# A change to a kernel

A Trainium2 kernel in raw Bass. Each change is traced through the code before it is run; then its result is given, and at the end why.

## The inputs

From the reference program:

~~~python
kernel_name = 'mk_gnn_preln_d1_gnn_r64_739004'
_drawn_inputs = setup_inputs
def setup_inputs(seed: int=0):
    np.random.seed(seed)
    _w = jnp.asarray
    def _rec_inputs():
        import jax
        import jax.numpy as jnp
        _gk = jax.random.key(seed)
        x = -0.000202 + 1 * jax.random.normal(jax.random.fold_in(_gk, 1), (100000, 128), jnp.float32)
        _s = jax.random.randint(jax.random.fold_in(_gk, 2), (25000,), 0, 100000, jnp.int32)
        _d = jax.random.randint(jax.random.fold_in(_gk, 3), (25000,), 0, 100000, jnp.int32)
        _loop = jnp.arange(100000, dtype=jnp.int32)
        src = jnp.concatenate([_s, _d, _loop])
        dst = jnp.concatenate([_d, _s, _loop])
        _o = jnp.argsort(dst, stable=True)
        src = src[_o]
        dst = dst[_o]
        return (x, src, dst)
    x, src, dst = _rec_inputs()
    def _L0_gnn_setup():
        import jax, jax.numpy as jnp
        import numpy as np
        N_NODES = 50000
        N_EDGES = 12500
        D_IN, D_HID, D_OUT = (128, 256, 128)
        key = jax.random.key(seed)
        ks = jax.random.split(key, 12)
        s = lambda k, fi, fo: jax.random.normal(k, (fi, fo), jnp.float32) * (1.0 / np.sqrt(fi))
        return {'features': jax.random.normal(ks[0], (N_NODES, D_IN), jnp.float32), 'ws0': s(ks[1], D_IN, D_HID), 'wn0': s(ks[2], D_IN, D_HID), 'b0': jnp.zeros((D_HID,), jnp.float32), 'ws1': s(ks[3], D_HID, D_HID), 'wn1': s(ks[4], D_HID, D_HID), 'b1': jnp.zeros((D_HID,), jnp.float32), 'ws2': s(ks[5], D_HID, D_OUT), 'wn2': s(ks[6], D_HID, D_OUT), 'b2': jnp.zeros((D_OUT,), jnp.float32), 'src': jax.random.randint(ks[7], (N_EDGES,), 0, N_NODES, jnp.int32), 'dst': jax.random.randint(ks[8], (N_EDGES,), 0, N_NODES, jnp.int32)}
    _L0_gnn_all = _L0_gnn_setup()
    _L0_gnn_in = {k: v for k, v in _L0_gnn_all.items() if k in ('ws0', 'wn0', 'b0', 'ws1', 'wn1', 'b1', 'ws2', 'wn2', 'b2')}
    del _L0_gnn_all
    return {'x': x, 'src': src, 'dst': dst, 'L0_gnn_ws0': _L0_gnn_in['ws0'], 'L0_gnn_wn0': _L0_gnn_in['wn0'], 'L0_gnn_b0': _L0_gnn_in['b0'], 'L0_gnn_ws1': _L0_gnn_in['ws1'], 'L0_gnn_wn1': _L0_gnn_in['wn1'], 'L0_gnn_b1': _L0_gnn_in['b1'], 'L0_gnn_ws2': _L0_gnn_in['ws2'], 'L0_gnn_wn2': _L0_gnn_in['wn2'], 'L0_gnn_b2': _L0_gnn_in['b2']}
def setup_inputs(seed=0):
    import zlib
    import numpy as np
    out = dict(_drawn_inputs(seed))
    spreads = {'L0_gnn_b0': (0.0, 0.1), 'L0_gnn_b1': (0.0, 0.1), 'L0_gnn_b2': (0.0, 0.1)}
    factors = {}
    for name, (base, spread) in spreads.items():
        noise = np.random.default_rng([zlib.crc32(name.encode()), seed]).standard_normal(out[name].shape)
        drawn = base * np.exp(spread * noise) if base else spread * noise
        out[name] = jnp.asarray(drawn.astype(out[name].dtype))
    for name, factor in factors.items():
        out[name] = (out[name] * factor).astype(out[name].dtype)
    return out
~~~

## The kernel

This version passes the check below. Parts that the changes do not touch are left out, as marked.

~~~python
import concourse.bass as bass
from concourse import mybir
from contextlib import ExitStack
FP32 = mybir.dt.float32
FP32R = mybir.dt.float32r
I32 = mybir.dt.int32
ALU = mybir.AluOpType
ACT = mybir.ActivationFunctionType
AX = mybir.AxisListType
P = 128
N_NODES = 100000
N_EDGES = 150000
D = 128
H = 256
PAIR = 2 * P
SLOTS = 4
PAIRS = -(-N_NODES // (PAIR * SLOTS)) * SLOTS
TILES = 2 * PAIRS
N_PAD = TILES * P
GROUP = 4 * P
GROUPS = N_PAD // GROUP
CHUNKS = 7
TP = TILES // CHUNKS
ROW = 120
ROWS = N_EDGES // ROW
WROWS = 3
WIN = WROWS * ROW
EP = 125
EW = N_EDGES // EP
SENTINEL = 1 << 20
EPS = 1e-5
NORM_SLOTS = 7
NORM_BEFORE_KEYS = 3
NORM_AFTER_KEYS = NORM_BEFORE_KEYS + P // 8
L1_SPLIT = 1
LAYER_MEM = 5 * CHUNKS * WIN
class Step:
    def __init__(self, use, slot, total, looped, slots):
        self.use, self.slot, self.total, self.looped, self.slots = use, slot, total, looped, slots
        self.n = use * slots + slot if not looped or slot else use * slots
        self.half = slot % 2
    def back(self, lag):
        at = self.slot - lag
        rounds = at // self.slots
        return Step(self.use + rounds if rounds else self.use, at % self.slots, self.total, self.looped, self.slots)
    def live(self):
        return self.looped or 0 <= self.n < self.total
    def has(self, earlier):
        return self.looped or self.n >= earlier
def peeled(step, first, last, total, slots=SLOTS):
    for n in range(first, last):
        step(Step(n // slots, n % slots, total, False, slots))
def looped(eng, step, first_use, last_use, total, slots=SLOTS):
    with eng.Fori(first_use, last_use) as i:
        for slot in range(slots):
            step(Step(i, slot, total, True, slots))
def pipeline(eng, step, total, lag, rounds=2, slots=SLOTS):
    assert lag < rounds * slots and total % slots == 0
    peeled(step, 0, rounds * slots, total, slots)
    looped(eng, step, rounds, total // slots, total, slots)
    peeled(step, total, total + lag, total, slots)
def build(nc, x, src, dst, ws0, wn0, b0, ws1, wn1, b1, ws2, wn2, b2, out):
    h0_dram = nc.dram_tensor("h0_rows", [N_PAD, D], FP32).ap()
    p_dram = nc.dram_tensor("p_rows", [N_PAD, H], FP32).ap()
    q_dram = nc.dram_tensor("q_rows", [N_PAD, H], FP32).ap()
    z_dram = nc.dram_tensor("z_rows", [N_PAD, D], FP32).ap()
    h0_sums = nc.dram_tensor("h0_sums", [N_PAD, D], FP32).ap()
    p_sums = nc.dram_tensor("p_sums", [N_PAD, H], FP32).ap()
    z_sums = nc.dram_tensor("z_sums", [N_PAD, D], FP32).ap()
    y_dram = nc.dram_tensor("y_rows", [N_PAD, D], FP32).ap()
    samples_dram = nc.dram_tensor("dst_samples", [EP, EW // ROW], FP32).ap()
    degree_dram = nc.dram_tensor("general_degrees", [N_PAD, 1], FP32).ap()
# ... lines 73 to 76 left out
    with ExitStack() as ctx:
        def sb(name, shape, dt=FP32):
            return ctx.enter_context(nc.sbuf_tensor(name, shape, dt))
        def sem(name):
            return ctx.enter_context(nc.semaphore(name))
        def sems(name, n=SLOTS):
            return [sem(f"{name}{i}") for i in range(n)]
# ... lines 84 to 93 left out
        b0_col = sb("b0_col", [P, 2])
        b1_rows = sb("b1_rows", [P, H])
        b2_rows = sb("b2_rows", [P, D])
        slot_index = sb("slot_index", [P, TILES], I32)
# ... lines 98 to 104 left out
        taken = [0]
        def part(a, b):
            at = taken[0]
            taken[0] += a * b
            assert taken[0] <= LAYER_MEM
            return layer_mem[:, at:at + a * b].rearrange("p (a b) -> p a b", a=a)
# ... lines 111 to 130 left out
        nodes_in = sb("nodes_in", [TP, CHUNKS])
        top8 = sb("top8", [TP, CHUNKS, 8])
        keys = sb("keys", [TP, CHUNKS, P])
        keys_t = sb("keys_t", [P, TILES])
        empty_t = sb("empty_t", [P, TILES])
        key_i = sb("key_i", [P, TILES], I32)
        node_i = sb("node_i", [P, TILES], I32)
        faults = sb("faults", [P, 8])
        fault_sum = sb("fault_sum", [P, 1])
        loaded_rows = [sb(f"loaded_rows{i}", [P, 2 * H]) for i in range(SLOTS)]
        stored_rows = [sb(f"stored_rows{i}", [P, 2 * H]) for i in range(SLOTS)]
        norm_rows = [t[:, :].rearrange("p (j f) -> p j f", j=4) for t in (loaded_rows + stored_rows)[:NORM_SLOTS]]
        stats = [sb(f"stats{i}", [P, 4, 6]) for i in range(NORM_SLOTS)]
        moments = [sb(f"moments{i}", [P, 4, 2]) for i in range(NORM_SLOTS)]
        std = [sb(f"std{i}", [P, 4]) for i in range(NORM_SLOTS)]
        rstd = [sb(f"rstd{i}", [P, 4]) for i in range(NORM_SLOTS)]
        shift = [sb(f"shift{i}", [P, 4]) for i in range(NORM_SLOTS)]
        own = [t[:, :].rearrange("p (j f) -> p j f", j=2) for t in loaded_rows]
        nbr = [part(2, H) for i in range(SLOTS)]
        nbr_hi = [sb(f"nbr_hi{i}", [P, 2, H], FP32R) for i in range(2)]
        nbr_lo = [sb(f"nbr_lo{i}", [P, 2, H], FP32R) for i in range(2)]
        gather_at = [sb(f"gather_at{i}", [P, 2], I32) for i in range(SLOTS)]
        select = [sb(f"select{i}", [P, 2, P], FP32R) for i in range(2)]
        degree = [sb(f"degree{i}", [P, 2]) for i in range(2)]
        own_scaled = [part(2, D) for i in range(2)]
        agg = [part(2, H) for i in range(2)]
        cat_hi = [sb(f"cat_hi{i}", [P, 2, PAIR], FP32R) for i in range(2)]
        cat_lo = [sb(f"cat_lo{i}", [P, 2, PAIR], FP32R) for i in range(2)]
        h1 = [part(2, PAIR) for i in range(2)]
        hid_hi = [sb(f"hid_hi{i}", [P, 2, PAIR], FP32R) for i in range(2)]
        hid_lo = [sb(f"hid_lo{i}", [P, 2, PAIR], FP32R) for i in range(2)]
        p_out = [t[:, :].rearrange("p (j f) -> p j f", j=2) for t in stored_rows]
        q_out = [part(2, H) for i in range(SLOTS)]
        q_rest = [part(2, H) for i in range(2)]
        z_out = [part(2, D) for i in range(SLOTS)]
        y_out = [part(2, D) for i in range(SLOTS)]
        x_in = [part(2, D) for i in range(SLOTS)]
        distance = [part(2, P) for i in range(2)]
        y_plus_sums = [part(2, D) for i in range(2)]
        x_plus_b2 = [part(2, D) for i in range(2)]
        src_all = win_src_mem[0:EP, 0:EW]
        ge_base = keys_t
        ge_taken = [0]
        def ge_part(rows, width):
            at = ge_taken[0]
            ge_taken[0] += width
            assert ge_taken[0] <= CHUNKS * WIN
            return wf_key_mem[0:rows, at:at + width]
        zero_rows = ge_part(P, 4 * H)
        ge_dst_b = ge_part(EP, EP)
        ge_same = ge_part(EP, EP)
        ge_before = ge_part(EP, EP)
        ge_mask = ge_part(EP, EP)
        ge_msg = ge_part(EP, H)
        ge_cur = ge_part(EP, H)
        ge_new = ge_part(EP, H)
        ge_src = sb("ge_src", [EP, 1], I32)
        ge_at = sb("ge_at", [EP, 1], I32)
        ge_put_at = sb("ge_put_at", [EP, 1], I32)
        ge_dst = sb("ge_dst", [EP, 1])
        ge_dup = sb("ge_dup", [EP, 1])
        ge_count = sb("ge_count", [EP, 1])
        ge_deg = sb("ge_deg", [EP, 1])
        ge_deg_new = sb("ge_deg_new", [EP, 1])
        ps = {k: [ctx.enter_context(nc.psum_tensor(f"ps_{k}{i}", [P, 512], FP32)) for i in range(2)]
              for k in ("agg", "turn", "hid", "out")}
        w_loaded, bias_loaded = sem("w_loaded"), sem("bias_loaded")
# ... lines 198 to 206 left out
        nbr_cleared = sem("nbr_cleared")
        x_loaded, stats_done, moments_ready = sems("x_loaded", NORM_SLOTS), sem("stats_done"), sem("moments_ready")
        std_ready, recip_done, norm_ready = sem("std_ready"), sem("recip_done"), sem("norm_ready")
        h0_ready, h0_stored = sem("h0_ready"), sems("h0_stored", NORM_SLOTS)
        class Layer:
            def __init__(self, n):
                self.own_loaded = sems(f"own_loaded_{n}_")
                self.index_copied = sem(f"index_copied_{n}")
                self.gathered = sems(f"gathered_{n}_")
                self.selected = sem(f"selected_{n}")
                if n == 1:
                    self.distance_made = sem("distance_made")
                self.summed = sem(f"summed_{n}")
                self.rows_ready = sem(f"rows_ready_{n}")
                self.stored = sems(f"stored_{n}_")
                if n < 2:
                    self.nbr_hi_ready = sem(f"nbr_hi_ready_{n}")
                    self.nbr_split = sem(f"nbr_split_{n}")
                    self.agg_ready = sem(f"agg_ready_{n}")
                    self.turned = sem(f"turned_{n}")
                    self.hi_ready = sem(f"turned_hi_ready_{n}")
                    self.lo_ready = sem(f"turned_lo_ready_{n}")
                    self.dense_done = sem(f"dense_done_{n}")
                if n == 0:
                    self.own_scaled = sem("own_scaled_done")
                    self.degree_done = sem("degree_done")
                    self.recip_done = sem("inv_degree_done")
                    self.scale_ready = sem("scale_ready")
                    self.hid_done = sem("hid_done")
                    self.h1_made = sem("h1_made")
                    self.h1_hi_ready = sem("h1_hi_ready")
                    self.h1_lo_ready = sem("h1_lo_ready")
                    self.p_ready = sem("p_ready")
                    self.q_rest_ready = sem("q_rest_ready")
                if n == 1:
                    self.z_ready = sem("z_ready")
                if n == 2:
                    self.x_loaded = sems("x_in_loaded")
                    self.y_added = sem("y_added")
        sp_may_load = sem("sp_may_load")
        pool_may_go = sem("pool_may_go")
        L0, L1, L2 = Layer(0), Layer(1), Layer(2)
        ge_loaded, ge_zeroed = sem("ge_loaded"), sem("ge_zeroed")
        ge_dve, ge_spread, ge_turned, ge_index = sem("ge_dve"), sem("ge_spread"), sem("ge_turned"), sem("ge_index")
        ge_fetched, ge_summed, ge_new_ready, ge_put = (
            sems("ge_fetched", 3), sem("ge_summed"), sem("ge_new_ready"), sems("ge_put", 3))
        ge_zero_made, ge_base_loaded, ge_index_set = sem("ge_zero_made"), sem("ge_base_loaded"), sem("ge_index_set")
        ge_cleared = sem("ge_cleared")
        ge_nodes_set = sem("ge_nodes_set")
        def pair_rows(table, s):
            return table[bass.ds(s.n * PAIR, PAIR), :].rearrange("(j p) f -> p j f", p=P)
        def group_rows(table, s):
            return table[bass.ds(s.n * GROUP, GROUP), :].rearrange("(p j) f -> p j f", p=P)
        def sum_bank(layer, s):
            return (ps["agg"] + ps["hid"])[s.half if layer is L0 else s.slot][:, :]
        def out_bank(j):
            return ps["out"][j][:, :]
        def all_stored(eng, stored, per_slot):
            for one in stored:
                eng.wait_ge(one, per_slot * 16)
        SLOT_USES = PAIRS // SLOTS
        GENERAL = [(h0_dram, h0_sums, D), (p_dram, p_sums, H), (z_dram, z_sums, D)]
        ZERO_ROWS = 4 * P
        block = ctx.enter_context(nc.Block())
        @block.sync
        def _(sp):
            sp.dma_start(dst_all[:, :], dst_flat).then_inc(dst_loaded, 16)
# ... lines 274 to 281 left out
            sp.dma_start(weights[:, W2:W2 + 2, D:2 * D], ws2.rearrange("(k p) n -> p k n", p=P)).then_inc(w_loaded, 16)
            for rows, b in ((b1_rows, b1), (b2_rows, b2)):
                sp.dma_start(rows[:, :], b.rearrange("(a n) -> a n", a=1).to_broadcast([P, b.shape[0]])
                             ).then_inc(bias_loaded, 16)
# ... lines 286 to 290 left out
            def load_x(s):
                if not s.live():
                    return
                if s.has(NORM_SLOTS):
                    sp.wait_ge(h0_stored[s.slot], s.use * 16)
                    sp.sem_inc(sp_may_load, 1)
                sp.dma_start(norm_rows[s.slot][:, :, :], group_rows(x, s)).then_inc(x_loaded[s.slot], 16)
            pipeline(sp, load_x, GROUPS, 0, slots=NORM_SLOTS)
            def general(pass_no):
                table, sums, width = GENERAL[pass_no]
                with sp.If(sp.value_load(general_flag[0:1, 0:1], min_val=0, max_val=1) != 0):
# ... lines 302 to 308 left out
                    with sp.Fori(0, GROUPS) as i:
                        sp.dma_start(sums[bass.ds(i * ZERO_ROWS, ZERO_ROWS), :]
                                     .rearrange("(p j) f -> p (j f)", p=P),
                                     zero_rows[:, 0:4 * width]).then_inc(ge_zeroed, 16)
# ... lines 313 to 320 left out
            def load_own(layer, table, width, s, freed):
                if not s.live():
                    return
                if s.has(SLOTS):
                    sp.wait_ge(freed, s.back(SLOTS).n + 1)
                    sp.sem_inc(sp_may_load, 1)
                sp.dma_start(own[s.slot][:, :, 0:width], pair_rows(table, s)).then_inc(layer.own_loaded[s.slot], 16)
# ... lines 328 to 330 left out
            pipeline(sp, lambda s: load_own(L0, h0_dram, D, s, L0.turned), PAIRS, 0)
            all_stored(sp, L0.stored, 2 * SLOT_USES)
            general(1)
            def layer1_transfers(s):
                load_own(L1, q_dram, H, s, L1.agg_ready)
                t = s.back(8)
                if t.live():
                    sp.wait_ge(L1.rows_ready, t.n + 1)
                    sp.sem_inc(sp_may_load, 1)
                    sp.dma_start(pair_rows(z_dram, t), z_out[t.slot][:, :, :]).then_inc(L1.stored[t.slot], 16)
                    sp.dma_start(pair_rows(y_dram, t), y_out[t.slot][:, :, :]).then_inc(L1.stored[t.slot], 16)
            pipeline(sp, layer1_transfers, PAIRS, 8, rounds=3)
            all_stored(sp, L1.stored, 2 * SLOT_USES)
            general(2)
            def layer2_loads(s):
                if s.live() and s.has(SLOTS):
                    sp.wait_ge(L2.rows_ready, s.back(SLOTS).n + 1)
                    sp.sem_inc(sp_may_load, 1)
                sp.dma_start(own[s.slot][:, :, 0:D], pair_rows(y_dram, s)).then_inc(L2.own_loaded[s.slot], 16)
                sp.dma_start(x_in[s.slot][:, :, :], pair_rows(x, s)).then_inc(L2.x_loaded[s.slot], 16)
            pipeline(sp, layer2_loads, PAIRS, 0)
            all_stored(sp, L2.stored, SLOT_USES)
        @block.gpsimd
        def _(pool):
# ... lines 355 to 362 left out
            for c in range(CHUNKS):
                for r in range(WROWS):
                    for rows, win in ((dst_rows, win_dst), (src_rows, win_src)):
                        pool.indirect_dma_start(win[:, c, r * ROW:(r + 1) * ROW], None, rows,
                                                bass.IndirectOffsetOnAxis(row_index[:, r, c:c + 1], axis=0),
                                                bounds_check=ROWS - 1, oob_is_err=False).then_inc(win_gathered, 16)
            limit = pool.alloc_register("last_row")
# ... lines 370 to 408 left out
            def gathers(layer, table, width):
                def gather(s):
                    if not s.live():
                        return
                    if s.has(SLOTS):
                        pool.wait_ge(L0.nbr_split if layer is L0 else layer.summed, s.back(SLOTS).n + 1)
                    pool.wait_ge(layer.index_copied, s.n + 1)
                    pool.sem_inc(pool_may_go, 1)
                    for j in range(2):
                        pool.indirect_dma_start(nbr[s.slot][:, j, 0:width], None, table,
                                                bass.IndirectOffsetOnAxis(gather_at[s.slot][:, j:j + 1], axis=0),
                                                bounds_check=last_row, oob_is_err=False
                                                ).then_inc(layer.gathered[s.slot], 16)
                def step(s):
# ... lines 423 to 426 left out
                    if t.live():
                        pool.wait_ge(L0.h1_hi_ready, t.n + 1)
                        if t.has(2):
                            pool.wait_ge(L0.dense_done, t.back(2).n + 1)
                        pool.sem_inc(pool_may_go, 1)
                        pool.tensor_tensor(hid_lo[t.half][:, :, :], h1[t.half][:, :, :],
# ... lines 433 to 438 left out
            def gather_pass(layer, pass_no):
                table, sums, width = GENERAL[pass_no]
                with pool.If(pool.value_load(general_flag[0:1, 0:1], min_val=0, max_val=1) != 0):
                    gathers(layer, sums, width)
                with pool.Else():
                    gathers(layer, table, width)
# ... lines 445 to 461 left out
        def _(act):
# ... lines 463 to 482 left out
            def nbr_hi_part(layer, s, tiles, width):
                if not s.live():
                    return
                act.wait_ge(layer.gathered[s.slot], (s.use + 1) * 32)
                if s.has(2):
                    act.wait_ge(layer.summed, s.back(2).n + 1)
                act.activation(nbr_hi[s.half][:, 0:tiles, 0:width], nbr[s.slot][:, 0:tiles, 0:width], ACT.Copy
                               ).then_inc(layer.nbr_hi_ready, 1)
            def layer0(first):
                nbr_hi_part(L0, first, 2, H)
                s = first.back(2)
                if s.live():
                    act.wait_ge(L0.own_loaded[s.slot], (s.use + 1) * 16)
                    act.wait_ge(L0.scale_ready, s.n + 1)
                    if s.has(2):
# ... lines 498 to 503 left out
                if t.live():
                    act.wait_ge(L0.dense_done, t.n + 1)
                    if t.has(SLOTS):
                        act.wait_ge(L0.stored[t.slot], t.use * 32)
                    for j in range(2):
                        last = act.activation(p_out[t.slot][:, j, :], out_bank(j)[:, 0:H], ACT.Copy)
                    last.then_inc(L0.p_ready, 1)
                t = first.back(3)
                if t.live():
# ... lines 513 to 518 left out
                if u.live():
                    act.wait_ge(L0.rows_ready, u.n + 1)
                    act.dma_start(pair_rows(p_dram, u), p_out[u.slot][:, :, :]).then_inc(L0.stored[u.slot], 16)
                    act.dma_start(pair_rows(q_dram, u), q_out[u.slot][:, :, :]).then_inc(L0.stored[u.slot], 16)
                t = first.back(4)
                if t.live():
# ... lines 525 to 533 left out
            def layer1(first):
# ... lines 535 to 549 left out
                if t.live():
                    act.wait_ge(L1.dense_done, t.n + 1)
                    if t.has(SLOTS):
                        act.wait_ge(L1.stored[t.slot], t.use * 32)
                    act.activation(z_out[t.slot][:, :, :],
                                   ps["out"][t.half][:, :].rearrange("p (j f) -> p j f", j=2)[:, :, 0:D],
                                   ACT.Copy).then_inc(L1.z_ready, 1)
                t = first.back(3)
                if t.live():
                    act.wait_ge(L1.turned, t.n + 1)
                    if t.has(2):
                        act.wait_ge(L1.dense_done, t.back(2).n + 1)
                    act.activation(hid_hi[t.half][:, :, :], ps["turn"][t.half][:, :].rearrange("p (k n) -> p k n", k=2),
                                   ACT.Relu).then_inc(L1.hi_ready, 1)
            pipeline(act, layer1, PAIRS, 5, rounds=3)
            def layer2(s):
                u = s.back(1)
                if u.live():
                    act.wait_ge(L2.rows_ready, u.n + 1)
                    act.dma_start(pair_rows(out, u), y_out[u.slot][:, :, :]).then_inc(L2.stored[u.slot], 16)
            pipeline(act, layer2, PAIRS, 1)
        @block.vector
        def _(dve):
# ... lines 573 to 584 left out
            def own_step(ins):
                done[0] += 1
                ins.then_inc(prep, 1)
                dve.wait_ge(prep, done[0])
# ... lines 589 to 606 left out
            def norm_step(s):
                if s.live():
                    dve.wait_ge(x_loaded[s.slot], (s.use + 1) * 16)
                    for j in range(4):
                        last = dve.bn_stats(stats[s.slot][:, j, :], norm_rows[s.slot][:, j, :])
# ... lines 612 to 624 left out
                if t.live():
                    dve.wait_ge(recip_done, t.n + 1)
                    dve.scalar_tensor_tensor(shift[t.slot][:, :], moments[t.slot][:, :, 0], -1.0, rstd[t.slot][:, :],
                                             op0=ALU.mult, op1=ALU.mult).then_inc(norm_ready, 1)
            peeled(norm_step, 0, 2 * NORM_SLOTS, GROUPS, NORM_SLOTS)
            looped(dve, norm_step, 2, NORM_BEFORE_KEYS, GROUPS, NORM_SLOTS)
# ... lines 631 to 649 left out
            own_step(dve.scalar_tensor_tensor(wf_key[:, :, :], wf_key[:, :, :], 1.0, wf_in[:, :, :],
                                              op0=ALU.add, op1=ALU.mult))
            own_step(dve.tensor_scalar(nodes_in[:, :], tile_base[:, :], -1.0, float(N_NODES), op0=ALU.mult, op1=ALU.add))
            own_step(dve.tensor_scalar(nodes_in[:, :], nodes_in[:, :], 0.0, float(P), op0=ALU.max, op1=ALU.min))
            own_step(dve.tensor_tensor(nodes_in[:, :], nodes_in[:, :], loop_count[:, :], ALU.not_equal))
# ... lines 655 to 658 left out
            with dve.Fori(NORM_BEFORE_KEYS, NORM_AFTER_KEYS) as i:
# ... lines 660 to 663 left out
                dve.wait_ge(prep, r * 2 + (picked + 1))
                dve.tensor_copy(keys[:, :, bass.ds(r * 8, 8)], top8[:, :, :])
                for c in range(CHUNKS):
                    last = dve.match_replace(wf_key[:, c, :], top8[:, c, :], wf_key[:, c, :], 0.0)
# ... lines 668 to 676 left out
            own_step(dve.tensor_copy(keys_t[:, 4 * TP:TILES], ps["turn"][1][:, 0:(CHUNKS - 4) * TP]))
            dve.tensor_scalar(key_i[:, :], keys_t[:, :], -1.0, None, op0=ALU.add)
            own_step(dve.tensor_scalar(empty_t[:, :], keys_t[:, :], 0.0, -float(SENTINEL), op0=ALU.is_equal,
                                       op1=ALU.mult))
            dve.tensor_scalar(slot_index[:, :], key_i[:, :], 7, None, op0=ALU.logical_shift_right)
            own_step(dve.tensor_scalar(node_i[:, :], key_i[:, :], P - 1, None, op0=ALU.bitwise_and))
            own_step(dve.tensor_tensor(slot_node[:, :], node_i[:, :], empty_t[:, :], ALU.add))
            dve.wait_ge(faults_summed, 1)
            own_step(dve.reduce_sum(fault_sum[:, :], ps["out"][0][:, 0:8], AX.X))
# ... lines 686 to 691 left out
            def general(pass_no):
                table, sums, width = GENERAL[pass_no]
                with dve.If(dve.value_load(general_flag[0:1, 0:1], min_val=0, max_val=1) != 0):
# ... lines 695 to 702 left out
                    with dve.Fori(0, EW) as i:
                        def mine(ins):
                            own[0] += 1
                            ins.then_inc(ge_dve, 1)
                            dve.wait_ge(ge_dve, i * steps + (first * steps + own[0]))
                        column = dst_all[:, bass.ds(i, 1)]
                        dve.tensor_copy(ge_src[:, :], src_all[:, bass.ds(i, 1)])
                        dve.tensor_copy(ge_at[:, :], column)
                        mine(dve.tensor_copy(ge_dst[:, :], column))
                        dve.tensor_scalar(ge_dst_b[:, :], iota_row[0:EP, 0:EP], 0.0, ge_dst[:, :], op0=ALU.mult,
                                          op1=ALU.add).then_inc(ge_spread, 1)
                        dve.wait_ge(ge_turned, i + (first + 1))
                        mine(dve.tensor_scalar(ge_same[:, :], ps["hid"][1][0:EP, 0:EP], ge_dst[:, :], None,
                                               op0=ALU.is_equal))
                        dve.reduce_sum(ge_count[:, :], ge_same[:, :], AX.X)
                        mine(dve.tensor_tensor(ge_mask[:, :], ge_same[:, :], ge_before[:, :], ALU.mult))
                        mine(dve.reduce_sum(ge_dup[:, :], ge_mask[:, :], AX.X))
                        mine(dve.tensor_scalar(ge_dup[:, :], ge_dup[:, :], 0.0, float(SENTINEL), op0=ALU.is_gt,
                                               op1=ALU.mult))
                        mine(dve.tensor_tensor(ge_put_at[:, :], ge_dst[:, :], ge_dup[:, :], ALU.add))
                        dve.sem_inc(ge_index, 1)
                        dve.wait_ge(ge_summed, i + (first + 1))
                        fetches = 3 if with_degree else 2
                        dve.wait_ge(ge_fetched[pass_no], i * (16 * fetches) + 16 * fetches)
                        if with_degree:
                            dve.tensor_tensor(ge_deg_new[:, :], ge_deg[:, :], ge_count[:, :], ALU.add)
                        dve.tensor_tensor(ge_new[:, 0:width], ps["hid"][0][0:EP, 0:width], ge_cur[:, 0:width],
                                          ALU.add).then_inc(ge_new_ready, 1)
                        puts = 2 if with_degree else 1
                        dve.wait_ge(ge_put[pass_no], i * (16 * puts) + 16 * puts)
                    if with_degree:
                        dve.wait_ge(ge_base_loaded, 16)
                        dve.wait_ge(ge_index_set, 1)
                        dve.tensor_scalar(base_degree[:, :], ge_base[:, :], 1.0, None, op0=ALU.max)
                        dve.tensor_scalar(slot_node[:, :], ge_base[:, :], 0.0, iota_col[:, :], op0=ALU.mult,
                                          op1=ALU.add).then_inc(ge_nodes_set, 1)
                        dve.wait_ge(ge_nodes_set, 1)
            def copies_index(layer, s):
                if not s.live():
                    return
                if s.has(SLOTS):
                    dve.wait_ge(layer.gathered[s.slot], s.use * 32)
                dve.tensor_copy(gather_at[s.slot][:, :], slot_index[:, bass.ds(s.n * 2, 2)]
                                ).then_inc(layer.index_copied, 1)
            def selects(layer, s):
                if not s.live():
                    return
                if s.has(2):
                    dve.wait_ge(layer.summed, s.back(2).n + 1)
                for j in range(2):
                    last = dve.tensor_scalar(select[s.half][:, j, :], iota_row[:, :],
                                             slot_node[:, bass.ds(s.n * 2 + j, 1)], None, op0=ALU.is_equal)
                last.then_inc(layer.selected, 1)
            def nbr_lo_part(layer, s, tiles, width):
                if not s.live():
                    return
                dve.wait_ge(layer.nbr_hi_ready, s.n + 1)
                if s.has(2):
                    dve.wait_ge(layer.summed, s.back(2).n + 1)
                dve.tensor_tensor(nbr_lo[s.half][:, 0:tiles, 0:width], nbr[s.slot][:, 0:tiles, 0:width],
                                  nbr_hi[s.half][:, 0:tiles, 0:width].bitcast(FP32), ALU.subtract
                                  ).then_inc(layer.nbr_split, 1)
            def means(layer, s, width, added):
                dve.wait_ge(layer.summed, s.n + 1)
                if s.has(2):
                    dve.wait_ge(layer.turned, s.back(2).n + 1)
                for j in range(2):
                    last = dve.scalar_tensor_tensor(agg[s.half][:, j, 0:width],
                                                    sum_bank(layer, s)[:, j * H:j * H + width],
                                                    inv_degree[:, bass.ds(s.n * 2 + j, 1)],
                                                    added[:, j, 0:width], op0=ALU.mult, op1=ALU.add)
                last.then_inc(layer.agg_ready, 1)
            general(0)
            def layer0(first):
                copies_index(L0, first)
                t = first.back(11)
                if t.live():
                    dve.wait_ge(L0.p_ready, t.n + 1)
                    if t.has(SLOTS):
                        dve.wait_ge(L0.stored[t.slot], t.use * 32)
                    if t.has(2):
                        dve.wait_ge(L0.rows_ready, t.back(2).n + 1)
                    for j in range(2):
                        last = dve.scalar_tensor_tensor(q_rest[t.half][:, j, :], p_out[t.slot][:, j, :],
                                                        self_scale[:, bass.ds(t.n * 2 + j, 1)], b1_rows[:, :],
                                                        op0=ALU.mult, op1=ALU.add)
                    last.then_inc(L0.q_rest_ready, 1)
                t = first.back(8)
                if t.live():
                    dve.wait_ge(L0.hi_ready, t.n + 1)
                    if t.has(2):
                        dve.wait_ge(L0.hid_done, t.back(2).n + 1)
                    dve.tensor_tensor(cat_lo[t.half][:, :, :], ps["turn"][t.half][:, :].rearrange("p (k n) -> p k n", k=2),
                                      cat_hi[t.half][:, :, :].bitcast(FP32), ALU.subtract).then_inc(L0.lo_ready, 1)
                selects(L0, first.back(4))
                t = first.back(11)
                if t.live():
                    dve.wait_ge(L0.q_rest_ready, t.n + 1)
                    for j in range(2):
                        last = dve.tensor_tensor(q_out[t.slot][:, j, :], out_bank(j)[:, H:2 * H],
                                                 q_rest[t.half][:, j, :], ALU.add)
                    last.then_inc(L0.rows_ready, 1)
                nbr_lo_part(L0, first.back(4), 2, H)
                s = first.back(5)
                if s.live():
                    dve.wait_ge(L0.summed, s.n + 1)
                    two = bass.ds(s.n * 2, 2)
                    counts = sum_bank(L0, s).rearrange("p (j f) -> p j f", j=2)[:, :, D]
                    dve.scalar_tensor_tensor(degree[s.half][:, :], counts, fast[:, :], base_degree[:, two],
                                             op0=ALU.mult, op1=ALU.add).then_inc(L0.degree_done, 1)
                t = s.back(4)
                if t.live():
                    dve.wait_ge(L0.h1_made, t.n + 1)
                    if t.has(2):
                        dve.wait_ge(L0.dense_done, t.back(2).n + 1)
                    dve.tensor_copy(hid_hi[t.half][:, :, :], h1[t.half][:, :, :]).then_inc(L0.h1_hi_ready, 1)
                if s.live():
                    dve.wait_ge(L0.degree_done, s.n + 1)
                    dve.reciprocal(inv_degree[:, two], degree[s.half][:, :]).then_inc(L0.recip_done, 1)
                if s.live():
                    dve.wait_ge(L0.recip_done, s.n + 1)
                    dve.tensor_scalar(self_scale[:, two], inv_degree[:, two], fast[:, :], None, op0=ALU.mult
                                      ).then_inc(L0.scale_ready, 1)
                t = s.back(1)
                if t.live():
                    dve.wait_ge(L0.own_scaled, t.n + 1)
                    means(L0, t, D, own_scaled[t.half])
            dve.wait_ge(nbr_cleared, 2 * SLOTS)
            dve.wait_ge(bias_loaded, 32)
            pipeline(dve, layer0, PAIRS, 11, rounds=4)
            general(1)
            def layer1(first):
                copies_index(L1, first)
                nbr_lo_part(L1, first.back(4), L1_SPLIT, H)
                s = first.back(5)
                t = s.back(2)
                if t.live():
                    dve.wait_ge(L1.hi_ready, t.n + 1)
                    if t.has(2):
                        dve.wait_ge(L1.dense_done, t.back(2).n + 1)
                    dve.scalar_tensor_tensor(hid_lo[t.half][:, :, :],
                                             ps["turn"][t.half][:, :].rearrange("p (k n) -> p k n", k=2), 0.0,
# ... lines 845 to 847 left out
                if t.live():
                    dve.wait_ge(L1.z_ready, t.n + 1)
                    if t.has(SLOTS):
                        dve.wait_ge(L1.stored[t.slot], t.use * 32)
                    for j in range(2):
                        last = dve.scalar_tensor_tensor(y_out[t.slot][:, j, :], z_out[t.slot][:, j, :],
                                                        self_scale[:, bass.ds(t.n * 2 + j, 1)],
                                                        ps["out"][t.half][:, j * H + D:(j + 1) * H],
                                                        op0=ALU.mult, op1=ALU.add)
                    last.then_inc(L1.rows_ready, 1)
                if s.live():
                    dve.wait_ge(L1.own_loaded[s.slot], (s.use + 1) * 16)
                    means(L1, s, H, own[s.slot])
            pipeline(dve, layer1, PAIRS, 9, rounds=4)
            general(2)
            def layer2(first):
# ... lines 864 to 866 left out
                if s.live():
                    dve.wait_ge(L2.own_loaded[s.slot], (s.use + 1) * 16)
                    dve.wait_ge(L2.summed, s.n + 1)
                    if s.has(2):
                        dve.wait_ge(L2.rows_ready, s.back(2).n + 1)
                    for j in range(2):
                        last = dve.scalar_tensor_tensor(y_plus_sums[s.half][:, j, :],
                                                        sum_bank(L2, s)[:, j * H:j * H + D],
                                                        inv_degree[:, bass.ds(s.n * 2 + j, 1)],
                                                        own[s.slot][:, j, 0:D], op0=ALU.mult, op1=ALU.add)
                    dve.wait_ge(L2.x_loaded[s.slot], (s.use + 1) * 16)
                    dve.tensor_tensor(x_plus_b2[s.half][:, :, :], x_in[s.slot][:, :, :],
                                      b2_rows[:, :].rearrange("p (a f) -> p a f", a=1).to_broadcast([P, 2, D]),
                                      ALU.add).then_inc(L2.y_added, 1)
                t = s.back(1)
                if t.live():
                    dve.wait_ge(L2.y_added, t.n + 1)
                    if t.has(SLOTS):
                        dve.wait_ge(L2.stored[t.slot], t.use * 16)
                    dve.tensor_tensor(y_out[t.slot][:, :, :], y_plus_sums[t.half][:, :, :], x_plus_b2[t.half][:, :, :],
                                      ALU.add).then_inc(L2.rows_ready, 1)
            pipeline(dve, layer2, PAIRS, 6, rounds=3)
        @block.tensor
        def _(pe):
# ... lines 891 to 915 left out
            def sums(layer, s, width, split):
# ... lines 917 to 920 left out
                if split < 2:
                    pe.wait_ge(layer.gathered[s.slot], (s.use + 1) * 32)
                pe.wait_ge(layer.selected, s.n + 1)
                banks = 2 if layer is L0 else SLOTS
                if s.has(banks):
                    pe.wait_ge(layer.y_added if layer is L2 else layer.agg_ready, s.back(banks).n + 1)
                for j in range(2):
                    o = sum_bank(layer, s)[:, j * H:j * H + width]
                    if j < split:
                        nc.tensor.matmul(o, select[s.half][:, j, :], nbr_hi[s.half][:, j, 0:width],
                                         start=True, stop=False)
                        last = nc.tensor.matmul(o, select[s.half][:, j, :], nbr_lo[s.half][:, j, 0:width],
                                                start=False, stop=True)
                    else:
                        last = nc.tensor.matmul(o, select[s.half][:, j, :].bitcast(FP32), nbr[s.slot][:, j, 0:width],
                                                start=True, stop=True)
                last.then_inc(layer.summed, 1)
            pe.wait_ge(w_ready, 1)
            pe.wait_ge(flag_set, 1)
            pe.wait_ge(nbr_cleared, 2 * SLOTS)
            general(0)
            def product(o, pairs):
                terms = [t for (a_hi, a_lo), (b_hi, b_lo) in pairs
                         for t in ((a_hi, b_hi), (a_hi, b_lo), (a_lo, b_hi))]
                for n, (a, b) in enumerate(terms):
                    ins = nc.tensor.matmul(o, a, b, start=n == 0, stop=n == len(terms) - 1)
                return ins
            def layer0(s):
                sums(L0, s, H, 2)
                t = s.back(5)
                if t.live():
                    pe.wait_ge(L0.h1_lo_ready, t.n + 1)
                    if t.has(1):
                        pe.wait_ge(L0.p_ready, t.back(1).n + 1)
                        pe.wait_ge(L0.rows_ready, t.back(1).n + 1)
                    for j in range(2):
                        nodes = slice(j * P, (j + 1) * P)
                        last = product(out_bank(j), [
                            ((hid_hi[t.half][:, m, nodes], hid_lo[t.half][:, m, nodes]),
                             tuple(w[:, W1 + 2 * m:W1 + 2 * m + 2, :].rearrange("p t n -> p (t n)") for w in (w_hi, w_lo)))
                            for m in range(2)])
                    last.then_inc(L0.dense_done, 1)
                t = s.back(2)
                if t.live():
                    pe.wait_ge(L0.agg_ready, t.n + 1)
                    pe.wait_ge(L0.own_loaded[t.slot], (t.use + 1) * 16)
                    if t.has(2):
                        pe.wait_ge(L0.lo_ready, t.back(2).n + 1)
                    for j in range(2):
                        for k, rows in enumerate((own[t.slot], agg[t.half])):
                            at = k * PAIR + j * P
                            last = nc.tensor.matmul(ps["turn"][t.half][:, at:at + P], rows[:, j, 0:D], ident[:, :],
                                                    is_transpose=True, start=True, stop=True)
                    last.then_inc(L0.turned, 1)
                t = s.back(3)
                if t.live():
                    pe.wait_ge(L0.lo_ready, t.n + 1)
                    if t.has(2):
                        pe.wait_ge(L0.h1_made, t.back(2).n + 1)
                    for m in range(2):
                        out_features = slice(m * P, (m + 1) * P)
                        last = product(ps["hid"][t.half][:, m * PAIR:(m + 1) * PAIR],
                                       [((w_hi[:, W0 + k, out_features], w_lo[:, W0 + k, out_features]),
                                         (cat_hi[t.half][:, k, :], cat_lo[t.half][:, k, :])) for k in range(2)])
                    last.then_inc(L0.hid_done, 1)
            pipeline(pe, layer0, PAIRS, 5)
            general(1)
            def layer1(s):
                sums(L1, s, H, L1_SPLIT)
                t = s.back(3)
                if t.live():
                    pe.wait_ge(L1.lo_ready, t.n + 1)
                    if t.has(2):
                        pe.wait_ge(L1.z_ready, t.back(2).n + 1)
                        pe.wait_ge(L1.rows_ready, t.back(2).n + 1)
                    for j in range(2):
                        o = ps["out"][t.half][:, j * H:(j + 1) * H]
                        nodes = slice(j * P, (j + 1) * P)
                        last = product(o, [((hid_hi[t.half][:, m, nodes], hid_lo[t.half][:, m, nodes]),
                                            (w_hi[:, W2 + m, :], w_lo[:, W2 + m, :])) for m in range(2)])
                    last.then_inc(L1.dense_done, 1)
                t = s.back(1)
                if t.live():
# ... lines 1004 to 1015 left out
INPUTS = ["x", "src", "dst", "L0_gnn_ws0", "L0_gnn_wn0", "L0_gnn_b0", "L0_gnn_ws1", "L0_gnn_wn1", "L0_gnn_b1",
          "L0_gnn_ws2", "L0_gnn_wn2", "L0_gnn_b2"]
def kernel(**inputs):
# ... lines 1019 to 1023 left out
    for name in INPUTS:
# ... lines 1025 to 1030 left out
        args.append(nc.dram_tensor(f"in_{name}", a.shape, mybir.dt.from_np(a.dtype), kind="ExternalInput").ap())
    out = nc.dram_tensor("out_rows", (N_PAD, D), FP32, kind="ExternalOutput").ap()
# ... lines 1033 to 1036 left out
~~~

## The check

Each version is built for the chip and then run in the instruction-level simulator with its race detector on. The run must end, and the outputs must be finite and agree with the reference within bounds. A version can fail by a data race, a semaphore race, a deadlock, NaN or inf, wrong values, a read of memory that it has not written, or a refusal by the build. The simulator fills memory that was never written with NaN and refuses most reads of bytes that still belong to an earlier tile.

## Change 1, to the kernel above

~~~diff
--- before.py
+++ after.py
@@ -161,7 +161,7 @@
         hid_lo = [sb(f"hid_lo{i}", [P, 2, PAIR], FP32R) for i in range(2)]
         p_out = [t[:, :].rearrange("p (j f) -> p j f", j=2) for t in stored_rows]
         q_out = [part(2, H) for i in range(SLOTS)]
-        q_rest = [part(2, H) for i in range(2)]
+        q_part = [part(2, H) for i in range(2)]
         z_out = [part(2, D) for i in range(SLOTS)]
         y_out = [part(2, D) for i in range(SLOTS)]
         x_in = [part(2, D) for i in range(SLOTS)]
@@ -237,7 +237,7 @@
                     self.h1_hi_ready = sem("h1_hi_ready")
                     self.h1_lo_ready = sem("h1_lo_ready")
                     self.p_ready = sem("p_ready")
-                    self.q_rest_ready = sem("q_rest_ready")
+                    self.q_part_ready = sem("q_part_ready")
                 if n == 1:
                     self.z_ready = sem("z_ready")
                 if n == 2:
@@ -777,16 +777,13 @@
                 copies_index(L0, first)
                 t = first.back(11)
                 if t.live():
-                    dve.wait_ge(L0.p_ready, t.n + 1)
-                    if t.has(SLOTS):
-                        dve.wait_ge(L0.stored[t.slot], t.use * 32)
+                    dve.wait_ge(L0.dense_done, t.n + 1)
                     if t.has(2):
                         dve.wait_ge(L0.rows_ready, t.back(2).n + 1)
                     for j in range(2):
-                        last = dve.scalar_tensor_tensor(q_rest[t.half][:, j, :], p_out[t.slot][:, j, :],
-                                                        self_scale[:, bass.ds(t.n * 2 + j, 1)], b1_rows[:, :],
-                                                        op0=ALU.mult, op1=ALU.add)
-                    last.then_inc(L0.q_rest_ready, 1)
+                        last = dve.tensor_tensor(q_part[t.half][:, j, :], out_bank(j)[:, H:2 * H], b1_rows[:, :],
+                                                 ALU.add)
+                    last.then_inc(L0.q_part_ready, 1)
                 t = first.back(8)
                 if t.live():
                     dve.wait_ge(L0.hi_ready, t.n + 1)
@@ -797,10 +794,14 @@
                 selects(L0, first.back(4))
                 t = first.back(11)
                 if t.live():
-                    dve.wait_ge(L0.q_rest_ready, t.n + 1)
+                    dve.wait_ge(L0.q_part_ready, t.n + 1)
+                    dve.wait_ge(L0.p_ready, t.n + 1)
+                    if t.has(SLOTS):
+                        dve.wait_ge(L0.stored[t.slot], t.use * 32)
                     for j in range(2):
-                        last = dve.tensor_tensor(q_out[t.slot][:, j, :], out_bank(j)[:, H:2 * H],
-                                                 q_rest[t.half][:, j, :], ALU.add)
+                        last = dve.scalar_tensor_tensor(q_out[t.slot][:, j, :], p_out[t.slot][:, j, :],
+                                                        self_scale[:, bass.ds(t.n * 2 + j, 1)], q_part[t.half][:, j, :],
+                                                        op0=ALU.mult, op1=ALU.add)
                     last.then_inc(L0.rows_ready, 1)
                 nbr_lo_part(L0, first.back(4), 2, H)
                 s = first.back(5)
@@ -952,7 +953,7 @@
                     pe.wait_ge(L0.h1_lo_ready, t.n + 1)
                     if t.has(1):
                         pe.wait_ge(L0.p_ready, t.back(1).n + 1)
-                        pe.wait_ge(L0.rows_ready, t.back(1).n + 1)
+                        pe.wait_ge(L0.q_part_ready, t.back(1).n + 1)
                     for j in range(2):
                         nodes = slice(j * P, (j + 1) * P)
                         last = product(out_bank(j), [
~~~

### Trace

1. The diff, hunk by hunk.
- Hunk 1 renames the SBUF buffers `q_rest` to `q_part`, still two `part(2, H)` pieces of `layer_mem`.
- Hunk 2 renames the semaphore `q_rest_ready` to `q_part_ready`.
- Hunk 3, first VectorE block of `layer0` (`t = first.back(11)`): the waits on `L0.p_ready` and `L0.stored[t.slot]` go, a wait on `L0.dense_done` comes, and the wait on `L0.rows_ready` of `t.back(2)` stays. The instruction now reads PSUM `out_bank(j)[:, H:2 * H]` and `b1_rows`, writes `q_part[t.half]`, and increments `q_part_ready`.
- Hunk 4, second VectorE block: it waits on `q_part_ready`, `p_ready` and `L0.stored[t.slot]`. It reads `p_out[t.slot]`, `self_scale` and `q_part[t.half]`, writes `q_out[t.slot]`, and increments `rows_ready`.
- Hunk 5, TensorE: before overwriting `out_bank(j)` it waits on `q_part_ready` of pair t-1 instead of `rows_ready`.

2. Sizes and names. N_NODES / (256 * 4) = 97.66, rounded up to 98, so PAIRS = 392 and pairs run from 0 to 391. The `part` calls keep their order and size, so no offset in `layer_mem` moves. Every printed use of `q_rest` and `q_rest_ready` is renamed by the diff. Parts of `layer0`, `step` and `sums` are left out, and nothing is assumed about them.

3. Values. Before: q_out = bank[H:2H] + (p_out * self_scale + b1). After: q_out = p_out * self_scale + (bank[H:2H] + b1). These are the same three terms in fp32 with a different order of addition, which changes only the last bits.

4. Legality of operands. The new `tensor_tensor` has one PSUM input, one SBUF input `b1_rows` of shape [128, 256], and an SBUF output [128, 256]. The Trainium skill, "PSUM — Partial Sum Buffer", allows a VectorE instruction at most one tensor input from PSUM, and this has one. The new `scalar_tensor_tensor` has two SBUF tensors and an SBUF pointer scalar of shape [128, 1], all starting at partition 0. Both are legal.

5. Can the two VectorE blocks race on `q_part`? For pair 0 the first block writes `q_part[0]` and raises `q_part_ready` to 1. The second block reads it after `dve.wait_ge(L0.q_part_ready, t.n + 1)`, value 1. For pair 200 the first block rewrites `q_part[0]`, last read by the second block of pair 198. `dve.wait_ge(L0.rows_ready, t.back(2).n + 1)` asks for 199, which that reader supplies. For pair 391 the value is 390, supplied by pair 389 on half 1. Both directions are closed.

6. Is `q_out[t.slot]` free when rewritten? Its reader is the store `act.dma_start(pair_rows(q_dram, u), q_out[u.slot]...)`, and each use of a slot adds 32 to `L0.stored[slot]`. Pair 4 (slot 0, use 1) waits for 32; pair 391 (slot 3, use 97) waits for 3104. The moved wait now sits directly before the write, with unchanged values.

7. Is `p_out[t.slot]` ready and still held? `dve.wait_ge(L0.p_ready, t.n + 1)` stands before the read in hunk 4. ScalarE rewrites the slot for pair t+4 only after `act.wait_ge(L0.stored[t.slot], t.use * 32)`. Those stores were issued after `act.wait_ge(L0.rows_ready, u.n + 1)`, which the new reader increments. The chain holds. `self_scale` for pair t is written six trips earlier on VectorE (`s = first.back(5)`); moving its read later in the same trip removes no ordering.

8. TensorE against the readers of `out_bank(j)`. `out_bank(j)` is `ps["out"][j]`, a [128, 512] fp32 tensor: 2048 bytes per partition, one whole bank, shared by all pairs. TensorE writes pair t after `p_ready >= t` (ScalarE finished pair t-1) and `q_part_ready >= t` (VectorE finished pair t-1). VectorE's PSUM read now lives in the block that increments `q_part_ready`, so hunk 5 names the right semaphore. For pair 1 both values are 1; for pair 391 both are 391. VectorE's read follows the write through `dve.wait_ge(L0.dense_done, t.n + 1)`. TensorE is ordered against both readers.

9. Are the two readers ordered against each other? ScalarE, for pair t:
`act.wait_ge(L0.dense_done, t.n + 1)`, then `act.activation(p_out[t.slot][:, j, :], out_bank(j)[:, 0:H], ACT.Copy)`.
VectorE, for the same pair:
`dve.wait_ge(L0.dense_done, t.n + 1)`, then `dve.tensor_tensor(q_part[t.half][:, j, :], out_bank(j)[:, H:2 * H], ...)`.
In the passing code VectorE's PSUM read came after `q_rest_ready`, whose producer came after `dve.wait_ge(L0.p_ready, t.n + 1)`, so ScalarE had left the bank. That wait has now moved behind the PSUM read.

10. Does any other wait supply the order? For pair 0, VectorE is at trip first = 11. Before the read it passes `copies_index`, waiting on `gathered[3] >= 64`, and `dense_done >= 1`; `t.has(2)` is false. Earlier trips wait on ScalarE semaphores for other pairs, such as `hi_ready` of `first.back(8)`, `nbr_hi_ready` of `first.back(4)` and `own_scaled` of `first.back(6)`. In trip 10 these concern pairs 2, 6 and 4. The lag of ScalarE's p_out block is set in lines left out, so whether one of these waits implies it cannot be read from the printed lines. A bound can be tested on `own_scaled`: it is produced at ScalarE's `first.back(2)`, so pair 4 comes from ScalarE trip 6, as does `nbr_hi_ready` of pair 6. `hi_ready` of pair 2 comes from the blocks at `first.back(3)` or `first.back(4)`, trip 5 or 6, placed after the p_out block. The p_out block of pair 0 needs `dense_done >= 1`, from TensorE trip 5, whose `sums` of pair 5 needs `selected` of pair 5, made in VectorE trip 9, and `nbr_hi` of pair 5 from ScalarE trip 5. So the p_out block of pair 0 can stand in ScalarE trip 6 or later.

11. That leaves a question: if the block stood in trip 6 ahead of the `hi_ready` producer, a VectorE wait in trip 10 could imply it. The store block `u`, printed between the `back(3)` and `back(4)` blocks, waits on `rows_ready`, and the pipeline lag is not printed. The only printed wait that names ScalarE's completion of the copy is `p_ready`, and VectorE meets `p_ready >= t + 1` only after its PSUM read. For pair 200 the wait `rows_ready >= 199` implies `p_ready >= 199`, and program order gives `p_ready >= 200`, both short of 201. On the printed lines, both engines are released by the same increment of `dense_done`.

12. Do disjoint columns help? ScalarE reads columns 0 to 255 and VectorE 256 to 511 of the same bank on all 128 partitions. The same skill page states that two engines on one bank and quadrant collide, reads against reads and disjoint columns included. Both loops go j = 0 then j = 1, so the overlap is likely.

13. Deadlock. TensorE now waits on an earlier VectorE event than before. VectorE's first block waits on `dense_done`, which `p_ready` already implied, and the moved waits come later in the trip with the same values. No new cycle forms, and each semaphore keeps one incrementing engine.

14. Weighing. Values, operands, SBUF hazards and progress all close. The open fault is the unordered ScalarE and VectorE access to `ps["out"][j]`, from pair 0 onward. The doubt is an implied order through unprinted lags. The forecast is a PSUM bank conflict reported as a data race.

Verdict before the run: it fails with a data race (chance of passing: 14 in 100).

### Result

The version failed with a data race.

~~~text
PsumBankConflict: PSUM bank conflict (core 0): Activation READ(ps_out0) and the earlier DVE READ(ps_out0) both use PSUM bank 6, partitions 0-31, and nothing orders them: the earlier instruction is DVE instruction #2322 and engine Activation is only synchronized with DVE instructions through #2309.
Prior Instruction I-3731 : DVE TensorTensor wait:S[dense_done_0]>=1 out=[dt.float32@layer_mem_set+6656:[[12600, 128], [1, 256]]] in=[dt.float32@ps_out0_set+256:[[512, 128], [1, 256]], dt.float32@b1_rows_set:[[256, 128], [1, 256]]] op=AluOpType.add 
Current Instruction I-2030 : ACT Activation wait:S[dense_done_0]>=1 out=[dt.float32@stored_rows0_set:[[512, 128], [1, 256]]] in=[dt.float32@ps_out0_set:[[512, 128], [1, 256]], 0, 1, 0] func=ActivationFunctionType.Copy 
~~~

## Trying a fix

Step 9 found it: DVE #2322 reads `ps_out0_set+256`, the Activation reads `ps_out0_set`, both behind `dense_done_0>=1`, and the Activation knows DVE only through #2309. The bank read needs `p_ready` first; at `q_part` this also covers `ps_out1`.

~~~diff
--- before.py
+++ after.py
@@ -778,5 +778,5 @@
                 t = first.back(11)
                 if t.live():
-                    dve.wait_ge(L0.dense_done, t.n + 1)
+                    dve.wait_ge(L0.p_ready, t.n + 1)
                     if t.has(2):
                         dve.wait_ge(L0.rows_ready, t.back(2).n + 1)
~~~

For pair t, `p_ready >= t + 1` follows both ScalarE reads, which follow `dense_done`, so VectorE enters either bank last. TensorE still waits on `p_ready` and `q_part_ready` before the next pair. The passing code had this wait at the same place, so no new cycle arises. The later `p_ready` wait is redundant but harmless, since every increment comes in order from ScalarE. A fault in a left-out line that needed the old `rows_ready` wait is the small remaining risk. Chance of passing: 93 in 100.

The patched version passed the check.

The run confirms that ordering VectorE's bank read behind ScalarE's copies clears the conflict, and that no further fault stops the check; the patched version was not run on a chip. The patch cures the fault. It gives up the overlap of the two readers on one pair, but keeps the change's reordered sum and the bank's release by `q_part_ready` instead of `rows_ready`.

## Why change 1 failed

The rule comes from the Trainium skill, "PSUM — Partial Sum Buffer": two engines on one bank and quadrant at once collide, reads against reads and disjoint columns included. In the passing kernel VectorE's PSUM read followed `q_rest_ready`, whose producer waited on `L0.p_ready`.

On a chip the harm comes when the reads overlap: the page reports `PSUM_COLLISION`, status 1004, and mostly wrong data for colliding readers (not run for this kernel).

The trace in hindsight. Step 9 decided it and holds: the `p_ready` wait had moved behind the PSUM read. Step 12, which also holds, supplied the rule for disjoint columns.

Step 10 rested on left-out lines: the producers of `own_scaled` and `hi_ready`, and the wait for `nbr_hi` inside `sums` (its `selected` wait is printed). Its bound "trip 6 or later" does not follow from printed lines. Step 11 built its question on that bound.

The failing run settles the doubt of steps 10, 11 and 14 for pair 0: no unprinted lag orders the two reads.

To carry over. When a change moves a PSUM read to an earlier block or swaps its wait for the producer's semaphore, list every other engine that reads or writes the same bank and 32-partition quadrant. Check that a wait, or a chain of waits, orders those accesses against each other, even on disjoint columns.
